# Embedding lookup, pairwise dot products and a three-layer perceptron in fp32

A Trainium2 kernel in raw Bass, and a series of changes to it. Each change is traced through the code, then its result is given.

The batch of 2048 is handled as 8 pairs of 128-sample tiles. Of the 27 tables, 21 are fetched by indirect DMAs from the GpSimd queue into `rows` and transposed by the tensor engine; the other six are held in `parts` and picked by matmuls against one-hot matrices that the vector engine builds in the three slots of `hot`. Each pair fills 18 banks, alternating between `pE[0]` and `pE[1]`, which the scalar engine copies into `embT`; the context columns go into slot 0 of `dots` with the last bank. The tensor engine forms dot products in rounds in `pG`, the vector and scalar engines copy them into `dots`, and `layer1`, `layer2` and `layer3` run one pair behind, with the last pair split into two halves. Counting semaphores such as `emb_ready`, `emb_copied`, `hot_made`, `dots_v`, `dots_s` and `h1_summed` order every handover between engines.

## The inputs

The reference program's inputs, by name, type and shape:

~~~text
dense_ctx: float32 [2048, 16]
ids: int32 [2048, 27]
tbl_0: float32 [1000, 128]
tbl_1: float32 [12500, 128]
tbl_2: float32 [125000, 128]
tbl_3: float32 [1250, 128]
tbl_4: float32 [1000, 128]
tbl_5: float32 [1250, 128]
tbl_6: float32 [1000, 128]
tbl_7: float32 [1250, 128]
tbl_8: float32 [1250, 128]
tbl_9: float32 [12500, 128]
tbl_10: float32 [12500, 128]
tbl_11: float32 [12500, 128]
tbl_12: float32 [1000, 128]
tbl_13: float32 [12500, 128]
tbl_14: float32 [1250, 128]
tbl_15: float32 [12500, 128]
tbl_16: float32 [12500, 128]
tbl_17: float32 [1000, 128]
tbl_18: float32 [1000, 128]
tbl_19: float32 [1250, 128]
tbl_20: float32 [12500, 128]
tbl_21: float32 [1250, 128]
tbl_22: float32 [1250, 128]
tbl_23: float32 [1250, 128]
tbl_24: float32 [1000, 128]
tbl_25: float32 [1250, 128]
tbl_26: float32 [1000, 128]
W_top1: float32 [367, 512]
b_top1: float32 [512]
W_top2: float32 [512, 256]
b_top2: float32 [256]
W_top3: float32 [256, 1]
~~~

## The kernel

This version passes the check below.

~~~python
import concourse.bass as bass
from concourse import mybir
F32 = mybir.dt.float32
F32R = mybir.dt.float32r
F16 = mybir.dt.float16
I32 = mybir.dt.int32
ALU = mybir.AluOpType
ACT = mybir.ActivationFunctionType
P = 128
QUAD = 32
NF = 27
D = 128
BATCH = 2048
TILES = BATCH // P
PAIRS = TILES // 2
CTX = 16
H1, H2 = 512, 256
C1, C2 = H1 // P, H2 // P
SG = 4
RG = 8
ROUNDS = P // (SG * RG)
NJ = NF - 1
JS = 7
PICKED = (17, 18, 26, 24, 0, 12)
NPICK = len(PICKED)
GATHERED = [f for f in range(NF) if f not in PICKED]
VOCAB = 1000
VP = 125
VC = VOCAB // VP
PARTS = 2
NHOT = 3
TG = 4
GROUPS = [GATHERED[n:n + TG] for n in range(0, len(GATHERED), TG)]
NTG = len(GROUPS)
assert len(GROUPS[-1]) + 2 <= TG
FIRST_TILE = [("rows", 0), ("rows", 1), ("rows", 2), ("rows", 3), ("pick", 0), ("pick", 1),
              ("rows", 4), ("pick", 2), ("pick", 3), ("rows", 5), ("pick", 4), ("pick", 5)]
FIRST_OF_ALL = [("pick", 0), ("rows", 0), ("pick", 1), ("rows", 1), ("pick", 2), ("rows", 2),
                ("pick", 3), ("rows", 3), ("rows", 4), ("rows", 5), ("pick", 4), ("pick", 5)]
SECOND_TILE = [("rows", g) for g in range(NTG)]
BANKS = len(FIRST_TILE) + len(SECOND_TILE)
assert BANKS % 2 == 0
assert all(FIRST_OF_ALL.index(x) <= FIRST_TILE.index(x)
           for x in [("rows", NTG - 1)] + [("pick", k) for k in range(NPICK - NHOT, NPICK)])
def runs(features):
    out = []
    for k, f in enumerate(features):
        if out and out[-1][1] + out[-1][2] == f:
            out[-1] = (out[-1][0], out[-1][1], out[-1][2] + 1)
        else:
            out.append((k, f, 1))
    return out
def emb_count(i, h, kind, k):
    first = FIRST_OF_ALL if isinstance(i, int) and i == 0 else FIRST_TILE
    n = len(first) + SECOND_TILE.index((kind, k)) if h else first.index((kind, k))
    return BANKS * i + n + 1
def build(nc, dense_ctx, ids, tables, W1, b1, W2, b2, W3, out):
    ids_tiles = ids.rearrange("(p t) f -> p t f", t=TILES)
    ctx_tiles = dense_ctx.rearrange("(p t) c -> p t c", t=TILES)
    ids_rows = nc.dram_tensor("ids_rows", (NPICK, BATCH), F16, kind="Internal").ap()
    from contextlib import ExitStack
    stack = ExitStack()
    with stack:
        def sb(name, shape, dt=F32):
            return stack.enter_context(nc.sbuf_tensor(name, shape, dt))
        def ps(name, shape):
            return stack.enter_context(nc.psum_tensor(name, shape, F32))
        def sem(name):
            return stack.enter_context(nc.semaphore(name))
        ids_sb = [sb(f"ids_{h}", [P, NF], I32) for h in range(2)]
        ctx_sb = sb("ctx_sb", [P, 2, CTX])
        rows = [sb(f"rows_{h}", [P, len(GATHERED), D]) for h in range(2)]
        embT = sb("embT", [P, 2 * P, QUAD])
        dots = sb("dots", [P, JS, 2 * P])
        w1_sb = sb("w1_sb", [P, JS, H1])
        w2_sb = sb("w2_sb", [P, C1, H2])
        w3_sb = sb("w3_sb", [P, C2])
        b1_sb = sb("b1_sb", [P, C1])
        b2_sb = sb("b2_sb", [P, C2])
        h1_sb = sb("h1_sb", [P, C1, 2 * P])
        h2_sb = sb("h2_sb", [P, C2, 2 * P])
        y_sb = sb("y_sb", [P, TILES])
        ident = sb("ident", [P, P])
        ids_all = sb("ids_all", [P, TILES, NF], I32)
        ids_f32 = sb("ids_f32", [P, NPICK, TILES])
        ids_f16 = sb("ids_f16", [NPICK * TILES, P], F16)
        ids_bc = sb("ids_bc", [P, NPICK, BATCH], F16)
        row_of_i32 = sb("row_of_i32", [P, VC], I32)
        row_of = sb("row_of", [P, VC])
        table_f32 = [sb(f"table_f32_{n}", [P, VC * D]) for n in range(2)]
        parts = sb("parts", [P, NPICK, PARTS, VC * D], F32R)
        hot = sb("hot", [P, NHOT, VC, 2 * P], F32R)
        pE = [ps(f"pE_{n}", [P, TG, P]) for n in range(2)]
        pG = [ps(f"pG_{n}", [P, RG, P]) for n in range(2)]
        pM = [ps(f"pM_{n}", [P, 2, 2 * P]) for n in range(2)]
        pY = pM[0][:, 1, 0:2]
        pI = pM[0][:, 0, 0:P]
        w_loaded = sem("w_loaded")
        ids_all_loaded = sem("ids_all_loaded")
        ids_cast = sem("ids_cast")
        ids_turned = sem("ids_turned")
        ids_f16_made = sem("ids_f16_made")
        ids_rows_stored = sem("ids_rows_stored")
        ids_bc_loaded = sem("ids_bc_loaded")
        row_of_steps = sem("row_of_steps")
        table_loaded = [sem(f"table_loaded_{n}") for n in range(2)]
        part_s = sem("part_s")
        part_v = sem("part_v")
        w1_zeroed = sem("w1_zeroed")
        ident_steps = sem("ident_steps")
        zeroed = sem("zeroed")
        ids_loaded = [sem(f"ids_loaded_{h}") for h in range(2)]
        ctx_loaded = sem("ctx_loaded")
        arrived = [[sem(f"arrived_{h}_{g}") for g in range(NTG)] for h in range(2)]
        rows_free = sem("rows_free")
        tiles_begun = sem("tiles_begun")
        hot_made = sem("hot_made")
        emb_ready = sem("emb_ready")
        emb_copied = sem("emb_copied")
        multiplied = sem("multiplied")
        dots_v = sem("dots_v")
        dots_s = sem("dots_s")
        h1_summed = sem("h1_summed")
        h1_v, h1_s = sem("h1_v"), sem("h1_s")
        h2_summed = sem("h2_summed")
        h2_v, h2_s = sem("h2_v"), sem("h2_s")
        y_summed = sem("y_summed")
        y_copied = sem("y_copied")
        stored = sem("stored")
        W_DMAS = (NF - 1) + 1 + 4
        block = stack.enter_context(nc.Block())
        @block.sync
        def _(sp):
            def load_ids(h, i):
                sp.dma_start(ids_sb[h][:, :], ids_tiles[:, 2 * i + h, :]).then_inc(ids_loaded[h], 16)
            def load_ctx(i):
                sp.dma_start(ctx_sb[:, :, :], ctx_tiles[:, bass.ds(2 * i, 2), :]).then_inc(ctx_loaded, 16)
            def load_table(k):
                sp.dma_start(table_f32[k % 2][0:VP, :], tables[PICKED[k]].rearrange("(p c) d -> p (c d)", c=VC))\
                  .then_inc(table_loaded[k % 2], 16)
            load_ids(0, 0)
            sp.dma_start(ids_all[:, :, :], ids_tiles).then_inc(ids_all_loaded, 16)
            load_table(0)
            load_table(1)
            load_ids(1, 0)
            load_ctx(0)
            sp.wait_ge(ids_f16_made, 1)
            sp.dma_start(ids_rows.rearrange("f (t p) -> (f t) p", p=P), ids_f16[:, :]).then_inc(ids_rows_stored, 16)
            sp.wait_ge(ids_rows_stored, 16)
            sp.dma_start(ids_bc[:, :, :], ids_rows.partition_broadcast(P)).then_inc(ids_bc_loaded, 16)
            for k in range(2, NPICK):
                sp.wait_ge(part_v, k - 1)
                load_table(k)
            sp.wait_ge(w1_zeroed, 1)
            for j in range(1, NF):
                r, s, first = j // JS, j % JS, j * (j - 1) // 2
                sp.dma_start(w1_sb[QUAD * r:QUAD * r + j, s, :], W1[first:first + j, :]).then_inc(w_loaded, 16)
            sp.dma_start(w1_sb[0:CTX, 0, :], W1[NF * (NF - 1) // 2:, :]).then_inc(w_loaded, 16)
            sp.dma_start(w2_sb[:, :, :], W2.rearrange("(c p) n -> p c n", p=P)).then_inc(w_loaded, 16)
            sp.dma_start(w3_sb[:, :], W3.rearrange("(c p) o -> p (c o)", p=P),
                         allow_slow_non_contiguous=True).then_inc(w_loaded, 16)
            sp.dma_start(b1_sb[:, :], b1.rearrange("(c p) -> p c", p=P),
                         allow_slow_non_contiguous=True).then_inc(w_loaded, 16)
            sp.dma_start(b2_sb[:, :], b2.rearrange("(c p) -> p c", p=P),
                         allow_slow_non_contiguous=True).then_inc(w_loaded, 16)
            with sp.Fori(1, PAIRS) as i:
                for h in range(2):
                    sp.wait_ge(emb_ready, emb_count(i - 1, h, "rows", NTG - 1))
                    load_ids(h, i)
                load_ctx(i)
            sp.wait_ge(y_copied, PAIRS + 2)
            sp.dma_start(out.rearrange("(p t) o -> p (t o)", t=TILES), y_sb[:, :]).then_inc(stored, 16)
            sp.wait_ge(stored, 16)
        @block.gpsimd
        def _(pool):
            def gather_pair(i, first):
                for h in range(2):
                    if not first:
                        pool.wait_ge(emb_ready, emb_count(i - 1, h, "rows", NTG - 1))
                        pool.sem_inc(rows_free, 1)
                    pool.wait_ge(ids_loaded[h], 16 * i + 16)
                    pool.sem_inc(tiles_begun, 1)
                    for g in range(NTG):
                        for k, f in enumerate(GROUPS[g]):
                            pool.indirect_dma_start(
                                rows[h][:, TG * g + k, :], None, tables[f],
                                bass.IndirectOffsetOnAxis(ids_sb[h][:, f:f + 1], 0),
                            ).then_inc(arrived[h][g], 16)
            pool.memset(ident[:, :], 0.0).then_inc(ident_steps, 1)
            pool.iota(row_of_i32[:, :], [[1, VC]], base=0, channel_multiplier=VC).then_inc(row_of_steps, 1)
            pool.wait_ge(ident_steps, 1)
            pool.affine_select(out=ident[:, :], in_=ident[:, :], compare_op=ALU.not_equal, fill=1.0,
                               base=0, pattern=[[-1, P]], channel_multiplier=1).then_inc(ident_steps, 1)
            gather_pair(0, True)
            with pool.Fori(1, PAIRS) as i:
                gather_pair(i, False)
        @block.tensor
        def _(pe):
            def bank_free(n, i, first):
                if n >= 2 or not first:
                    pe.wait_ge(emb_copied, BANKS * i + n - 1)
            def transpose_group(h, g, n, i, first=False):
                pe.wait_ge(arrived[h][g], 16 * len(GROUPS[g]) * (i + 1))
                bank_free(n, i, first)
                for k in range(len(GROUPS[g])):
                    last = nc.tensor.transpose(pE[n % 2][:, k, :], rows[h][:, TG * g + k, :], ident[:, :])
                if g == NTG - 1 and h == 1:
                    pe.wait_ge(ctx_loaded, 16 * i + 16)
                    for k in range(2):
                        last = nc.tensor.transpose(pE[n % 2][0:CTX, TG - 2 + k, :], ctx_sb[:, k, :], ident[:, :])
                last.then_inc(emb_ready, 1)
            def pick(k, n, i, first=False):
                if first:
                    pe.wait_ge(part_v, k + 1)
                pe.wait_ge(hot_made, NPICK * i + k + 1)
                bank_free(n, i, first)
                for c in range(VC):
                    for part in range(PARTS):
                        last = nc.tensor.matmul(
                            pE[n % 2][:, 0:2, :].rearrange("p a b -> p (a b)"), parts[0:VP, k, part, D * c:D * c + D],
                            hot[0:VP, k % NHOT, c, :], start=(c + part == 0), stop=(c == VC - 1 and part == PARTS - 1))
                last.then_inc(emb_ready, 1)
            def multiply_round(h, k, i, first=False):
                if k == 0:
                    pe.wait_ge(emb_copied, BANKS * i + (len(FIRST_TILE), BANKS)[h])
                if not (first and k < 2):
                    pe.wait_ge(dots_v, 2 * ROUNDS * i + ROUNDS * h + k - 1)
                    pe.wait_ge(dots_s, 2 * ROUNDS * i + ROUNDS * h + k - 1)
                for n in range(RG):
                    s = P * h + SG * (RG * k + n)
                    last = nc.tensor.matmul(
                        pG[k % 2][:, n, 0:SG * NJ],
                        embT[:, s:s + SG, :].rearrange("p s f -> p (s f)"),
                        embT[:, s:s + SG, 1:NF], start=True, stop=True)
                last.then_inc(multiplied, 1)
            def layer1(n, rounds, at=0, size=2 * P):
                pe.wait_ge(dots_v, rounds)
                pe.wait_ge(dots_s, rounds)
                pe.wait_ge(y_copied, n + 1)
                for c in range(C1):
                    for s in range(JS):
                        last = nc.tensor.matmul(pM[c // 2][:, c % 2, 0:size], w1_sb[:, s, P * c:P * c + P],
                                                dots[:, s, at:at + size], start=(s == 0), stop=(s == JS - 1))
                    if c % 2:
                        last.then_inc(h1_summed, 1)
            def layer2(n, size=2 * P):
                pe.wait_ge(h1_s, 2 * n + 2)
                pe.wait_ge(h1_v, 2 * n + 2)
                for c in range(C2):
                    for k in range(C1):
                        last = nc.tensor.matmul(pM[c][:, 0, 0:size], w2_sb[:, k, P * c:P * c + P], h1_sb[:, k, 0:size],
                                                start=(k == 0), stop=(k == C1 - 1))
                    last.then_inc(h2_summed, 1)
            def layer3(n, size=2 * P):
                pe.wait_ge(h2_s, n + 1)
                pe.wait_ge(h2_v, n + 1)
                for h in range(size // P):
                    for k in range(C2):
                        last = nc.tensor.matmul(pY[:, h:h + 1], h2_sb[:, k, P * h:P * h + P],
                                                w3_sb[:, k:k + 1], start=(k == 0), stop=(k == C2 - 1))
                last.then_inc(y_summed, 1)
            def first_tile(i, first):
                for n, (kind, k) in enumerate(FIRST_OF_ALL if first else FIRST_TILE):
                    if kind == "rows":
                        transpose_group(0, k, n, i, first)
                        if not first and k < ROUNDS:
                            multiply_round(1, k, i - 1)
                    else:
                        pick(k, n, i, first)
            def second_tile(i, first, last):
                for g in range(NTG):
                    transpose_group(1, g, len(FIRST_TILE) + g, i, first)
                    if g == 0 and not first:
                        layer1(i - 1, 2 * ROUNDS * i)
                    if 1 <= g <= ROUNDS:
                        multiply_round(0, g - 1, i, first)
                    if g == 2 and not first:
                        layer2(i - 1)
                    if g == 3 and not first:
                        layer3(i - 1)
                if last:
                    pe.wait_ge(emb_copied, BANKS * (i + 1))
                    layer1(i, 2 * ROUNDS * i + ROUNDS, 0, P)
            pe.wait_ge(ident_steps, 2)
            pe.wait_ge(ids_cast, 1)
            nc.tensor.transpose(pI[0:NPICK * TILES, :], ids_f32[:, :, :].rearrange("p f t -> p (f t)"), ident[:, :])\
                .then_inc(ids_turned, 1)
            first_tile(0, True)
            pe.wait_ge(zeroed, 2)
            second_tile(0, True, False)
            pe.wait_ge(w_loaded, 16 * W_DMAS)
            with pe.Fori(1, PAIRS - 1) as i:
                first_tile(i, False)
                second_tile(i, False, False)
            first_tile(PAIRS - 1, False)
            second_tile(PAIRS - 1, False, True)
            multiply_round(1, 0, PAIRS - 1)
            layer2(PAIRS - 1, P)
            multiply_round(1, 1, PAIRS - 1)
            layer3(PAIRS - 1, P)
            multiply_round(1, 2, PAIRS - 1)
            multiply_round(1, 3, PAIRS - 1)
            layer1(PAIRS, 2 * ROUNDS * PAIRS, P, P)
            layer2(PAIRS, P)
            layer3(PAIRS, P)
        def copy_dots(copy, h, k, quadrants, done):
            for q in quadrants:
                for r in range(4):
                    j0, j1 = max(JS * r, 1), min(JS * r + JS, NF)
                    s0 = P * h + SG * RG * k + q
                    last = copy(
                        dots[QUAD * r:QUAD * r + QUAD, j0 - JS * r:j1 - JS * r, s0:s0 + SG * RG - SG + 1:SG]
                        .rearrange("p j n -> p n j"),
                        pG[k % 2][QUAD * q:QUAD * q + QUAD, :, NJ * q + j0 - 1:NJ * q + j1 - 1])
            last.then_inc(done, 1)
        def copy_embeddings(copy, bank, h, kind, k):
            if kind == "pick":
                f = PICKED[k]
                last = copy(embT[:, :, f], bank[:, 0:2, :].rearrange("p a b -> p (a b)"))
            else:
                if h == 1 and k == NTG - 1:
                    copy(dots[0:CTX, 0, :], bank[0:CTX, TG - 2:TG, :].rearrange("p a b -> p (a b)"))
                for at, f, count in runs(GROUPS[k]):
                    last = copy(embT[:, P * h:P * h + P, f:f + count].rearrange("p s f -> p f s"),
                                bank[:, at:at + count, :])
            last.then_inc(emb_copied, 1)
        @block.vector
        def _(dve):
            def make_hot(k, i, first):
                if k >= NHOT:
                    dve.wait_ge(emb_ready, emb_count(i, 0, "pick", k - NHOT))
                elif not first:
                    dve.wait_ge(emb_ready, emb_count(i - 1, 0, "pick", k + NHOT * ((NPICK - 1 - k) // NHOT)))
                for c in range(VC):
                    last = nc.vector.tensor_scalar(hot[0:VP, k % NHOT, c, :], ids_bc[0:VP, k, bass.ds(2 * P * i, 2 * P)],
                                                   row_of[0:VP, c:c + 1], None, ALU.is_equal)
                last.then_inc(hot_made, 1)
            def copy_round(h, k, i):
                dve.wait_ge(multiplied, 2 * ROUNDS * i + ROUNDS * h + k + 1)
                copy_dots(nc.vector.tensor_copy, h, k, (0, 1), dots_v)
            def relu1(n, size=2 * P):
                dve.wait_ge(h1_summed, 2 * n + 2)
                for c in (2, 3):
                    nc.vector.tensor_scalar(h1_sb[:, c, 0:size], pM[1][:, c % 2, 0:size], b1_sb[:, c:c + 1], 0.0,
                                            ALU.add, ALU.max).then_inc(h1_v, 1)
            def relu2(n, size=2 * P):
                dve.wait_ge(h2_summed, C2 * n + 2)
                nc.vector.tensor_scalar(h2_sb[:, 1, 0:size], pM[1][:, 0, 0:size], b2_sb[:, 1:2], 0.0,
                                        ALU.add, ALU.max).then_inc(h2_v, 1)
            def copy_y(n, at, size=2):
                dve.wait_ge(y_summed, n + 1)
                nc.vector.tensor_copy(y_sb[:, bass.ds(at, size)], pY[:, 0:size]).then_inc(y_copied, 1)
            def first_tile(i):
                for r in range(ROUNDS):
                    copy_round(1, r, i - 1)
                    if r % 2:
                        make_hot(r // 2, i, False)
                for k in range(2, NPICK):
                    make_hot(k, i, False)
            def second_tile(i):
                relu1(i - 1)
                copy_round(0, 0, i)
                copy_round(0, 1, i)
                relu2(i - 1)
                copy_round(0, 2, i)
                copy_y(i - 1, 2 * (i - 1))
                copy_round(0, 3, i)
            dve.wait_ge(ids_all_loaded, 16)
            for k, f in enumerate(PICKED):
                last = nc.vector.tensor_copy(ids_f32[:, k, :], ids_all[:, :, f])
            last.then_inc(ids_cast, 1)
            dve.wait_ge(row_of_steps, 1)
            nc.vector.tensor_copy(row_of[:, :], row_of_i32[:, :]).then_inc(row_of_steps, 1)
            for k in range(NPICK):
                dve.wait_ge(part_s, k + 1)
                nc.vector.tensor_tensor(parts[0:VP, k, 1, :], table_f32[k % 2][0:VP, :], parts[0:VP, k, 0, :],
                                        ALU.subtract).then_inc(part_v, 1)
                if k == 0:
                    dve.wait_ge(row_of_steps, 2)
                    dve.wait_ge(ids_bc_loaded, 16)
                if k < NHOT:
                    make_hot(k, 0, True)
            nc.vector.memset(embT[:, :, NF:QUAD], 0.0).then_inc(zeroed, 1)
            make_hot(NHOT, 0, True)
            nc.vector.memset(dots[:, :, :], 0.0).then_inc(zeroed, 1)
            nc.vector.memset(w1_sb[:, :, :], 0.0).then_inc(w1_zeroed, 1)
            for k in range(NHOT + 1, NPICK):
                make_hot(k, 0, True)
            nc.vector.memset(y_sb[:, :], 0.0).then_inc(y_copied, 1)
            dve.wait_ge(zeroed, 2)
            for r in range(ROUNDS):
                copy_round(0, r, 0)
            dve.wait_ge(w_loaded, 16 * W_DMAS)
            with dve.Fori(1, PAIRS - 1) as i:
                first_tile(i)
                second_tile(i)
            first_tile(PAIRS - 1)
            second_tile(PAIRS - 1)
            relu1(PAIRS - 1, P)
            copy_round(1, 0, PAIRS - 1)
            relu2(PAIRS - 1, P)
            copy_round(1, 1, PAIRS - 1)
            copy_y(PAIRS - 1, TILES - 2, 1)
            copy_round(1, 2, PAIRS - 1)
            copy_round(1, 3, PAIRS - 1)
            relu1(PAIRS, P)
            relu2(PAIRS, P)
            copy_y(PAIRS, TILES - 1, 1)
        @block.scalar
        def _(act):
            def copy_bank(h, n, kind, k, i):
                act.wait_ge(emb_ready, BANKS * i + n + 1)
                copy_embeddings(nc.scalar.copy, pE[n % 2], h, kind, k)
            def copy_round(h, k, i):
                act.wait_ge(multiplied, 2 * ROUNDS * i + ROUNDS * h + k + 1)
                copy_dots(nc.scalar.copy, h, k, (2, 3), dots_s)
            def relu1(n, size=2 * P):
                act.wait_ge(h1_summed, 2 * n + 1)
                for c in (0, 1):
                    nc.scalar.activation(h1_sb[:, c, 0:size], pM[0][:, c, 0:size], ACT.Relu, bias=b1_sb[:, c:c + 1])\
                        .then_inc(h1_s, 1)
            def relu2(n, size=2 * P):
                act.wait_ge(h2_summed, C2 * n + 1)
                nc.scalar.activation(h2_sb[:, 0, 0:size], pM[0][:, 0, 0:size], ACT.Relu, bias=b2_sb[:, 0:1])\
                    .then_inc(h2_s, 1)
            def first_tile(i, first):
                for n, (kind, k) in enumerate(FIRST_OF_ALL if first else FIRST_TILE):
                    copy_bank(0, n, kind, k, i)
                    if kind == "rows" and not first and k < ROUNDS:
                        copy_round(1, k, i - 1)
            def second_tile(i, first, last):
                for g in range(NTG):
                    copy_bank(1, len(FIRST_TILE) + g, "rows", g, i)
                    if g == 0 and not first:
                        relu1(i - 1)
                    if 1 <= g <= ROUNDS:
                        copy_round(0, g - 1, i)
                    if g == 2 and not first:
                        relu2(i - 1)
                if last:
                    relu1(i, P)
            act.wait_ge(ids_turned, 1)
            nc.scalar.copy(ids_f16[:, :], pI[0:NPICK * TILES, :]).then_inc(ids_f16_made, 1)
            for k in range(NPICK):
                act.wait_ge(table_loaded[k % 2], 16 * (k // 2) + 16)
                nc.scalar.copy(parts[0:VP, k, 0, :], table_f32[k % 2][0:VP, :]).then_inc(part_s, 1)
            first_tile(0, True)
            act.wait_ge(zeroed, 2)
            second_tile(0, True, False)
            act.wait_ge(w_loaded, 16 * W_DMAS)
            with act.Fori(1, PAIRS - 1) as i:
                first_tile(i, False)
                second_tile(i, False, False)
            first_tile(PAIRS - 1, False)
            second_tile(PAIRS - 1, False, True)
            copy_round(1, 0, PAIRS - 1)
            relu2(PAIRS - 1, P)
            for r in range(1, ROUNDS):
                copy_round(1, r, PAIRS - 1)
            relu1(PAIRS, P)
            relu2(PAIRS, P)
_TABLES = [f"tbl_{f}" for f in range(NF)]
_INS = ["dense_ctx", "ids", *_TABLES, "W_top1", "b_top1", "W_top2", "b_top2", "W_top3"]
def kernel(**inputs):
    import numpy as _np
    import concourse.bacc as _bacc
    from concourse import mybir as _mybir
    from concourse.bass_utils import run_bass_kernel_spmd as _run
    nc = _bacc.Bacc("TRN2", target_bir_lowering=False, num_devices=1)
    arrays, aps = {}, {}
    for name in _INS:
        a = _np.ascontiguousarray(inputs[name])
        arrays[f"in_{name}_dram"] = a
        aps[name] = nc.dram_tensor(f"in_{name}_dram", a.shape, _mybir.dt.from_np(a.dtype), kind="ExternalInput").ap()
    out = nc.dram_tensor("out_0_dram", (BATCH, 1), _mybir.dt.float32, kind="ExternalOutput").ap()
    build(nc, aps["dense_ctx"], aps["ids"], [aps[t] for t in _TABLES], aps["W_top1"], aps["b_top1"],
          aps["W_top2"], aps["b_top2"], aps["W_top3"], out)
    r = _run(nc, [arrays], core_ids=[0])
    return r.results[0]["out_0_dram"]
~~~

## The check

Each version is built for the chip and then run in the instruction-level simulator with its race detector on. The run must end, and the outputs must be finite and agree with the reference within bounds. A version can fail by a data race (a PSUM bank conflict among them), a semaphore race, a deadlock, NaN or inf, wrong values, a read of memory that it has not written, or a refusal by the build. The simulator fills memory that was never written with NaN and refuses most reads of bytes that still belong to an earlier tile.

## Change 1, to the kernel above

~~~diff
--- before.py
+++ after.py
@@ -437,8 +437,8 @@
                         copy_round(0, g - 1, i)
                     if g == 2 and not first:
                         relu2(i - 1)
-                if last:
-                    relu1(i, P)
+                    if g == ROUNDS and last:
+                        relu1(i, P)
             act.wait_ge(ids_turned, 1)
             nc.scalar.copy(ids_f16[:, :], pI[0:NPICK * TILES, :]).then_inc(ids_f16_made, 1)
             for k in range(NPICK):
~~~

In the last pair's second tile the scalar engine now runs `relu1(i, P)` after the round at `g == ROUNDS`, ahead of the last `copy_bank`, instead of after the group loop. Two things are to be checked: whether the `h1_summed` count that `relu1` awaits can be reached without that last `copy_bank`, and whether `layer2(PAIRS - 2)` has finished reading `h1_sb` before `relu1` overwrites it.

`PAIRS` is 8, so the moved call is `relu1(7, P)`, and its `act.wait_ge(h1_summed, 2 * n + 1)` asks for 15. Each `layer1` call gives two increments, and the calls for pairs 0 to 6 give 14. The fifteenth comes from `layer1(i, 2 * ROUNDS * i + ROUNDS, 0, P)`, which stands behind `pe.wait_ge(emb_copied, BANKS * (i + 1))`, that is 18 × 8 = 144.

`copy_embeddings` gives one increment per bank. On reaching `relu1` the scalar engine has copied 7 × 18 banks and banks 0 to 16 of the last pair, 143 in all. The tensor engine fills bank 17, whose `bank_free` asks only for 142, then waits for 144. That increment belongs to the last `copy_bank`, which now follows `relu1`. The scalar engine holds at 14 of 15 and the tensor engine at 143 of 144, each waiting on the other.

`layer2(6)` is issued at `g == 2`, before `layer1(7)`. The Trainium skill ("TensorE: Matmul & The Clock Gate") states that matmuls complete in program order, so count 15 would cover its reads of `h1_sb`. That count never arrives.

Verdict: it deadlocks.

Result: the version deadlocked.

~~~text
DeadlockException: Deadlock detected!
simulate(): machine quiescent with 29 timeline(s) still parked — deadlock:
  core 0 I-1366: parked on SemWait { wait: SyncWait { sync_type: semaphore, id: 134, ant_name: Some("emb_copied"), wait_mode: sem_ge_imm, wait_value: Some(144), wait_reg: None }, receive_overhead_ns: 12 }
  core 0 I-139: parked on SemWait { wait: SyncWait { sync_type: semaphore, id: 145, ant_name: Some("y_copied"), wait_mode: sem_ge_imm, wait_value: Some(10), wait_reg: None }, receive_overhead_ns: 0 }
  core 0 I-1970: parked on SemWait { wait: SyncWait { sync_type: semaphore, id: 138, ant_name: Some("h1_summed"), wait_mode: sem_ge_imm, wait_value: Some(16), wait_reg: None }, receive_overhead_ns: 7 }
[cut]
~~~

## Change 2, to the kernel above

~~~diff
--- before.py
+++ after.py
@@ -51,8 +51,7 @@
             out.append((k, f, 1))
     return out
 def emb_count(i, h, kind, k):
-    first = FIRST_OF_ALL if isinstance(i, int) and i == 0 else FIRST_TILE
-    n = len(first) + SECOND_TILE.index((kind, k)) if h else first.index((kind, k))
+    n = len(FIRST_TILE) + SECOND_TILE.index((kind, k)) if h else FIRST_TILE.index((kind, k))
     return BANKS * i + n + 1
 def build(nc, dense_ctx, ids, tables, W1, b1, W2, b2, W3, out):
     ids_tiles = ids.rearrange("(p t) f -> p t f", t=TILES)
@@ -444,8 +443,8 @@
             for k in range(NPICK):
                 act.wait_ge(table_loaded[k % 2], 16 * (k // 2) + 16)
                 nc.scalar.copy(parts[0:VP, k, 0, :], table_f32[k % 2][0:VP, :]).then_inc(part_s, 1)
+            act.wait_ge(zeroed, 2)
             first_tile(0, True)
-            act.wait_ge(zeroed, 2)
             second_tile(0, True, False)
             act.wait_ge(w_loaded, 16 * W_DMAS)
             with act.Fori(1, PAIRS - 1) as i:
~~~

`emb_count` now takes every first-tile position from `FIRST_TILE`, and the scalar engine waits for `zeroed` to reach 2 before `first_tile(0, True)` rather than after it. Two things are to be checked: whether each first-pair `make_hot` count covers the `pick` that last read its `hot` slot, and whether `zeroed` can reach 2 without any `emb_copied` increment from `first_tile(0, True)`.

The first-pair waits that use `emb_count` are those of `make_hot(3)`, `make_hot(4)` and `make_hot(5)`, which reuse the slots of picks 0, 1 and 2. `FIRST_TILE` holds these picks at 4, 5 and 7, giving counts 5, 6 and 8. `FIRST_OF_ALL` issues them at 0, 2 and 4, so they end at counts 1, 3 and 5. Every count covers its reader.

`zeroed` gets its first increment from the memset of `embT[:, :, NF:QUAD]` and its second from the memset of `dots`. Between them stands `make_hot(NHOT, 0, True)`, which now waits for `emb_ready` 5. The tensor engine fills banks 0 and 1 without a wait in `bank_free`, bringing `emb_ready` to 2. Bank 2 waits for `emb_copied` 18 × 0 + 2 - 1 = 1.

That increment comes from the first `copy_bank`, behind the moved `act.wait_ge(zeroed, 2)`. The scalar engine thus waits at `zeroed` 1 of 2, the vector engine at `emb_ready` 2 of 5, and the tensor engine at `emb_copied` 0 of 1. The circle is closed.

Verdict: it deadlocks.

Result: the version deadlocked.

~~~text
DeadlockException: Deadlock detected!
simulate(): machine quiescent with 49 timeline(s) still parked — deadlock:
  core 0 I-1547: parked on SemWait { wait: SyncWait { sync_type: semaphore, id: 133, ant_name: Some("emb_ready"), wait_mode: sem_ge_imm, wait_value: Some(5), wait_reg: None }, receive_overhead_ns: 7 }
  core 0 I-1548: parked on DeviceAcquire { device: Engine { engine: DVE, component: WAIT_STAGE }, role: OTHER, parts: DeviceParts { mask: 65535, mode: 0 } }
  core 0 I-1549: parked on DeviceAcquire { device: Engine { engine: DVE, component: WAIT_STAGE }, role: OTHER, parts: DeviceParts { mask: 65535, mode: 0 } }
  core 0 I-1550: parked on DeviceAcquire { device: Engine { engine: DVE, component: WAIT_STAGE }, role: OTHER, parts: DeviceParts { mask: 65535, mode: 0 } }
[cut]
~~~

## Change 3, to the kernel above

~~~diff
--- before.py
+++ after.py
@@ -51,8 +51,7 @@
             out.append((k, f, 1))
     return out
 def emb_count(i, h, kind, k):
-    first = FIRST_OF_ALL if isinstance(i, int) and i == 0 else FIRST_TILE
-    n = len(first) + SECOND_TILE.index((kind, k)) if h else first.index((kind, k))
+    n = len(FIRST_TILE) + SECOND_TILE.index((kind, k)) if h else FIRST_TILE.index((kind, k))
     return BANKS * i + n + 1
 def build(nc, dense_ctx, ids, tables, W1, b1, W2, b2, W3, out):
     ids_tiles = ids.rearrange("(p t) f -> p t f", t=TILES)
~~~

`emb_count` now takes every first-tile position from `FIRST_TILE`, including for the first pair, whose first tile is filled in the order of `FIRST_OF_ALL`. Two things are to be checked: whether each first-pair wait in `make_hot` still covers the `pick` that last read that `hot` slot, and whether the tensor engine can reach each awaited `emb_ready` count with only the `hot_made` increments already given.

The only calls of `emb_count` with an integer pair of 0 are in `make_hot(k, 0, True)` for `k` 3, 4 and 5, which overwrite `hot` slots 0, 1 and 2 after picks 0, 1 and 2. `FIRST_OF_ALL` puts these picks at 0, 2 and 4, so their reads end at `emb_ready` 1, 3 and 5. `FIRST_TILE` puts them at 4, 5 and 7, so the waits now ask for 5, 6 and 8. Each is later than its reader.

Count 5 needs banks 0 to 4: picks 0, 1, 2 and row groups 0, 1. These ask for `hot_made` 3, which `make_hot` 0 to 2 gave without an `emb_ready` wait. The `part_v` counts that these and the later picks ask for are all given before `make_hot(3)`. Count 6 adds `("rows", 2)`, which needs no one-hot. Count 8 adds pick 3, needing the `hot_made` 4 that `make_hot(3)` has given, and `("rows", 3)`.

`bank_free` asks for `emb_copied` up to 6 here. The scalar engine copies those banks in `first_tile(0, True)`, ahead of its `act.wait_ge(zeroed, 2)`; the tensor engine's `zeroed` wait also follows its first tile. No wait depends on a later step of its own engine.

Verdict: it passes the check.

Result: the version passed the check.
